# Block 1 of the opening: its four Y operands move from direct transposed matmuls with ACT copies to the steady-state make_y and DVE-transpose path

A Trainium2 kernel in raw Bass, reviewed for correctness before it was run.

## The reference

~~~python
import numpy as np
import jax
import jax.numpy as jnp
def _softmax(x, axis=-1):
    return jax.nn.softmax(x, axis=axis)
def _gelu(x):
    return jax.nn.gelu(x, approximate=True)
def _silu(x):
    return jax.nn.silu(x)
def _sigmoid(x):
    return jax.nn.sigmoid(x)
def _layernorm(x, axis=-1, eps=1e-05):
    m = jnp.mean(x, axis=axis, keepdims=True)
    v = jnp.var(x, axis=axis, keepdims=True)
    return (x - m) / jnp.sqrt(v + eps)
def _scatter_add(tgt, idx, src, axis=0):
    return tgt.at[idx].add(src)
def _segment_sum(src, seg, n):
    return jax.ops.segment_sum(src, seg, n)
kernel_name = 'mk_adaln_ffn_d1_seqx_r4_cbbf86'
def setup_inputs(seed: int=0):
    np.random.seed(seed)
    _w = jnp.asarray
    def _rec_inputs():
        import jax
        import jax.numpy as jnp
        _rk = jax.random.key(seed)
        x = -7.109e-05 + 0.9999 * jax.random.normal(jax.random.fold_in(_rk, 1), (64, 64, 1024), jnp.float32)
        _lenS = 64 - jax.random.randint(jax.random.fold_in(_rk, 7), (64,), 0, max(1, 64 // 4) + 1, jnp.int32)
        _lenS2 = 64 - jax.random.randint(jax.random.fold_in(_rk, 8), (64,), 0, max(1, 64 // 4) + 1, jnp.int32)
        itok_B_0_15 = jax.random.randint(jax.random.fold_in(_rk, 11), (64,), 0, 16, jnp.int32)
        return (x, itok_B_0_15)
    x, itok_B_0_15 = _rec_inputs()
    def _L0_cond_setup():
        import jax, jax.numpy as jnp
        import numpy as np
        B, C, T = (64, 64, 1024)
        S, D = (16, 64)
        key = jax.random.key(seed)
        k1, k2, k3 = jax.random.split(key, 3)
        x = jax.random.normal(k1, (B, C, T), dtype=jnp.float32)
        condition = jax.random.randint(k2, (B,), 0, S, dtype=jnp.int64)
        bound = float(np.sqrt(6.0 / C))
        weights = jax.random.uniform(k3, (S, C, D), dtype=jnp.float32, minval=-bound, maxval=bound)
        return {'x': x, 'condition': condition, 'weights': weights}
    _L0_cond_all = _L0_cond_setup()
    _L0_cond_in = {k: v for k, v in _L0_cond_all.items() if k in ('weights',)}
    del _L0_cond_all
    def _L0_ffn_setup():
        import jax, jax.numpy as jnp
        import numpy as np
        NUM_EXPERTS = 4
        HIDDEN = 1024
        RANK = 8
        ALPHA = 8.0
        SCALE = ALPHA / RANK
        key = jax.random.key(seed)
        ks = jax.random.split(key, 6)
        B, T, H, E, R = (4, 1024, HIDDEN, NUM_EXPERTS, RANK)
        x = jax.random.normal(ks[0], (B, T, H), dtype=jnp.float32)
        W_up = jax.random.normal(ks[1], (H, H), dtype=jnp.float32) / np.sqrt(H)
        gate_w = jax.random.normal(ks[2], (E, H), dtype=jnp.float32) / np.sqrt(H)
        expert_bias = jnp.zeros((E,), dtype=jnp.float32)
        lora_A = jax.random.normal(ks[3], (E, R, H), dtype=jnp.float32) / np.sqrt(H)
        lora_B = jax.random.normal(ks[4], (E, H, R), dtype=jnp.float32) * 0.01
        return {'x': x, 'W_up': W_up, 'gate_w': gate_w, 'expert_bias': expert_bias, 'lora_A': lora_A, 'lora_B': lora_B}
    _L0_ffn_all = _L0_ffn_setup()
    _L0_ffn_in = {k: v for k, v in _L0_ffn_all.items() if k in ('W_up', 'gate_w', 'expert_bias', 'lora_A', 'lora_B')}
    del _L0_ffn_all
    return {'x': x, 'itok_B_0_15': itok_B_0_15, 'L0_cond_weights': _L0_cond_in['weights'], 'L0_ffn_W_up': _L0_ffn_in['W_up'], 'L0_ffn_gate_w': _L0_ffn_in['gate_w'], 'L0_ffn_expert_bias': _L0_ffn_in['expert_bias'], 'L0_ffn_lora_A': _L0_ffn_in['lora_A'], 'L0_ffn_lora_B': _L0_ffn_in['lora_B']}
def reference(x, itok_B_0_15, L0_cond_weights, L0_ffn_W_up, L0_ffn_gate_w, L0_ffn_expert_bias, L0_ffn_lora_A, L0_ffn_lora_B):
    import jax
    import jax.numpy as jnp
    def _L0_cond_ref(x, condition, weights):
        import jax, jax.numpy as jnp
        import numpy as np
        B, C, T = (64, 64, 1024)
        S, D = (16, 64)
        W = weights[condition]
        return jnp.einsum('bct,bcd->bdt', x, W)
    def _L0_ffn_ref(x, W_up, gate_w, expert_bias, lora_A, lora_B):
        import jax, jax.numpy as jnp
        import numpy as np
        NUM_EXPERTS = 4
        HIDDEN = 1024
        RANK = 8
        ALPHA = 8.0
        SCALE = ALPHA / RANK
        B, T, H = x.shape
        E = gate_w.shape[0]
        x_flat = x.reshape(-1, H)
        logits = x_flat @ gate_w.T + expert_bias
        top1 = jnp.argmax(logits, axis=-1)
        one_hot = jax.nn.one_hot(top1, E, dtype=x_flat.dtype)
        base_out = jnp.einsum('bth,oh->bto', x, W_up)
        z = jnp.einsum('nh,erh->ner', x_flat, lora_A)
        d = jnp.einsum('ner,ehr->neh', z, lora_B) * SCALE
        delta = jnp.einsum('neh,ne->nh', d, one_hot)
        return base_out + delta.reshape(B, T, H)
    x = x + _L0_ffn_ref(_L0_cond_ref(x, itok_B_0_15, L0_cond_weights), L0_ffn_W_up, L0_ffn_gate_w, L0_ffn_expert_bias, L0_ffn_lora_A, L0_ffn_lora_B)
    return x
_drawn_inputs = setup_inputs
def setup_inputs(seed=0):
    import zlib
    import numpy as np
    out = dict(_drawn_inputs(seed))
    spreads = {'L0_ffn_expert_bias': (0.0, 0.1)}
    factors = {}
    for name, (base, spread) in spreads.items():
        noise = np.random.default_rng([zlib.crc32(name.encode()), seed]).standard_normal(out[name].shape)
        drawn = base * np.exp(spread * noise) if base else spread * noise
        out[name] = jnp.asarray(drawn.astype(out[name].dtype))
    for name, factor in factors.items():
        out[name] = (out[name] * factor).astype(out[name].dtype)
    return out
~~~

## The kernel before

This version passed the check below.

Parts that the change does not touch are left out, as marked.

~~~python
import concourse.bass as bass
from concourse import mybir
from contextlib import ExitStack
def adaln_ffn_kernel(
    nc: bass.Bass,
    x: bass.AP,
    cond_index: bass.AP,
    cond_weights: bass.AP,
    w_up: bass.AP,
    gate_w: bass.AP,
    expert_bias: bass.AP,
    lora_a: bass.AP,
    lora_b: bass.AP,
    out: bass.AP,
):
    fp32 = mybir.dt.float32
    fp32r = mybir.dt.float32r
    i32 = mybir.dt.int32
    ALU = mybir.AluOpType
    ACT = mybir.ActivationFunctionType
    AX = mybir.AxisListType
    B, C, T = x.shape
    S, _, D = cond_weights.shape
    O, _ = w_up.shape
    E, R, _ = lora_a.shape
    P = 128
    KC = T // P
    OC = O // P
    KH = KC // 2
    OH = OC // 2
    HALF = T // 2
    ER = E * R
    GC = E + ER
    BANK = 512
    QUARTER = BANK // 2
    STRIP = 32
    BLOCKS = B // 4
    WARM_UP = 62
    ROUTE_STEPS = 7
# ... lines 40 to 42 left out
    OPS = ["a11", "a12", "a22", "s1", "s2", "s4", "s3"]
    ROUTED = ["a11", "a12", "s2", "s3"]
    WIDE = BANK + GC
    ctx = ExitStack()
    with ctx:
        def sb(name, shape, dt):
            return ctx.enter_context(nc.sbuf_tensor(name, shape, dt))
        def banks(name, n):
            return ctx.enter_context(nc.psum_tensor(name, [P, n, BANK], fp32))
        def sem(name):
            return ctx.enter_context(nc.semaphore(name))
# ... lines 54 to 57 left out
        w_raw = raw.enter_context(nc.sbuf_tensor("w_raw", [P, OH, T], fp32))
# ... lines 59 to 81 left out
        t_sb = early.enter_context(nc.sbuf_tensor("t_sb", [P, OH, BANK], fp32))
        b12_sb = early.enter_context(nc.sbuf_tensor("b12_sb", [P, OH, BANK], fp32))
        lora_b4 = early.enter_context(nc.sbuf_tensor("lora_b4", [P, OC, 4, ER], fp32))
        lora_b_sb = early.enter_context(nc.sbuf_tensor("lora_b_sb", [P, E, OC, R], fp32))
        router_sb = early.enter_context(nc.sbuf_tensor("router_sb", [GC, T], fp32))
# ... lines 87 to 90 left out
        rebuilt_b22 = middle.enter_context(nc.sbuf_tensor("rebuilt_b22", [P, 2, 2, 2, QUARTER], fp32))
# ... lines 92 to 170 left out
        PAIRS = BLOCKS // 2 - 1
        LAST = BLOCKS - 1
        def in_pairs(eng, even, odd):
            even(2, 0)
            odd(3, 0, False)
            with eng.Fori(0, PAIRS - 2) as group:
                even(group * 2 + 4, group + 1)
                odd(group * 2 + 5, group + 1, False)
            even(LAST - 1, PAIRS - 1)
            odd(LAST, PAIRS - 1, True)
        SUM_AT = {5: 1, 6: 2, 3: 3, 7: 4}
        QUARTER_AT = {2: 1, 1: 2, 5: 3, 3: 4, 6: 5, 7: 6, 4: 7}
        FINE_AT = {5: 1, 7: 2, 6: 3, 4: 4}
        def sums(g, n):
            return 4 * g + SUM_AT[n]
        def quarters(g, n):
            return 7 * g + QUARTER_AT[n]
        def wide(ap):
            return ap.rearrange("q (a n) -> q a n", a=2)
        def x_part(par, t, half):
            return x_sb[:, 2 * par + t, half * BANK:(half + 1) * BANK]
        TURNED, HIGH, LOW = 1, 2, 3
        FORMED = 1
        WEIGHT_OF = {"b11": "a11", "b21": "a12", "b22": "s4", 1: "s1", 2: "s2", 3: "s3", 4: "a22"}
        BANK_OF = {("b21", 0): (bank_b, 0), ("b11", 0): (bank_y, 0), ("b12", 0): (y_ps, 1),
                   ("b22", 0): (bank_x, 0), "gate": (bank_y, 1), ("b11", 1): (y_ps, 1),
                   ("b21", 1): (bank_x, 1), ("b12", 1): (bank_y, 1), ("b22", 1): (bank_x, 0),
                   ("b11", 2): (bank_y, 1), ("b12", 2): (y_ps, 0), ("b22", 2): (bank_c, 0),
                   ("b11", 3): (y_ps, 0), ("b12", 3): (y_ps, 1), ("b22", 3): (y_ps, 1), "lora0": (bank_c, 0),
                   "lora1": (bank_b, 0), ("b21", 2): (y_ps, 1), ("b21", 3): (y_ps, 0)}
        LAST_TURNED = ("b21", 3)
        FIRST_Y = [(0, 1), (0, 0), (1, 0), (1, 1), (2, 0), (3, 0), (3, 1), (2, 1)]
        FIRST_Y_BANK = [(y_ps, 0), (y_ps, 0), (bank_x, 0), (y_ps, 0), (bank_c, 0), (bank_b, 0), (bank_c, 0), (bank_b, 0)]
        Y_AT = {name: n + 1 for n, name in enumerate(FIRST_Y)}
        def bank_of(name):
            bank, n = BANK_OF[name]
            return bank[:, n, :]
        def first_y_bank(t, h):
            bank, n = FIRST_Y_BANK[Y_AT[t, h] - 1]
            return bank[:, n, :]
        def by_k(ap):
            return ap.rearrange("q (k n) -> q k n", n=P)
        def t_place(k, c):
            return {1: t_sb[:, c, :], 2: b12_sb[:, c, :], 3: bank_of(("b11", c)), 4: bank_of(("b21", c))}[k]
        def strips(ap, j):
            return ap.rearrange("q (c j n) -> q j c n", j=4, n=STRIP)[:, j, :, :]
        def raw_slot(row):
            return row // OH * 2 + row % 2
        def low_sum(eng, k, c):
            eng.wait_ge(t_stage[k][c], HIGH)
            eng.tensor_tensor(turn_target(WEIGHT_OF[k], c, 1), by_k(t_place(k, c)),
                              turn_target(WEIGHT_OF[k], c, 0).bitcast(fp32), ALU.subtract).then_inc(t_stage[k][c], 1)
        def columns(ap, n):
            return ap[:, n * QUARTER:(n + 1) * QUARTER]
        def two(ap):
            return ap.rearrange("q (k n) -> q k n", k=2)
        QUARTER_SUM = {5: q_sum[5][:, :], 6: q_sum[6][:, :], 3: columns(a22_even, 1), 7: columns(a22_even, 0)}
        REBUILT = {(k, n): rebuilt_b22[:, k, n, :, :] for k in range(2) for n in range(2)}
        FINE_SUM = {5: REBUILT[0, 0], 7: REBUILT[0, 1], 6: REBUILT[1, 1], 4: REBUILT[1, 0]}
        def weight_quarter(part, k, n):
            return w_of["a22"][:, part, 2 * k:2 * k + 2, n * QUARTER:(n + 1) * QUARTER]
        def fine_weight(n, part):
            return weight_quarter(part, 0, 1) if n == 4 else w_q[n][:, part, :, :]
        def low_operand(eng, op, src, q):
            eng.wait_ge(high[op], q + 1)
            eng.tensor_tensor(hl[op][:, 1, :, :], by_k(src[:, :]), hl[op][:, 0, :, :].bitcast(fp32), ALU.subtract)\
               .then_inc(low[op], 1)
        def turn_target(op, c, part):
            at = c * P + (GC if op in ROUTED and c >= 2 else 0)
# ... lines 240 to 244 left out
        def add_s1(eng, q, second=a22):
            eng.wait_ge(y_summed, 4 * q + 4)
            eng.tensor_tensor(s1_sum[:, :], a21[:, :], second[:, :], ALU.add).then_inc(s1_added, 1)
        def add_s2(eng, q):
            eng.wait_ge(s1_added, q + 1)
            eng.tensor_tensor(s2_sum[:, :], s1_sum[:, :], a11[:, :], ALU.subtract).then_inc(s2_added, 1)
        def add_s3(eng, q):
            eng.wait_ge(s1_added, q + 1)
            eng.tensor_tensor(a21[:, :], a11[:, :], a21[:, :], ALU.subtract).then_inc(s3_added, 1)
        def add_s4(eng, q):
            eng.wait_ge(s2_added, q + 1)
            eng.wait_ge(low["a12"], q + 1)
            eng.tensor_tensor(a12[:, :], a12[:, :], s2_sum[:, :], ALU.subtract).then_inc(s4_added, 1)
        @block.sync
        def _(sp):
            def load_pair(q, par, t):
                for b in range(2):
                    rows = slice(b * C, (b + 1) * C)
                    index = sp.value_load(index_sb[0:1, bass.ds(4 * q + 2 * t + b, 1)], min_val=0, max_val=S - 1)
                    sp.dma_start(cond_pair[rows, 2 * par + t, b * D:(b + 1) * D],
                                 cond_weights[bass.ds(index, 1), :, :].rearrange("s c d -> (s c) d"))\
                       .then_inc(pair_loaded[2 * par + t], 16)
            def load_first_pair(q, t):
                sp.wait_ge(index_loaded, 16)
# ... lines 269 to 281 left out
            load_w_up(1)
            sp.dma_start(x_sb[:, 0, :], x_pairs[0]).then_inc(x_loaded[0], 16)
            load_first_pair(0, 0)
            load_w_up(5)
            load_w_up(2)
            load_w_up(6)
            load_first_pair(0, 1)
            sp.dma_start(x_sb[:, 1, :], x_pairs[1]).then_inc(x_loaded[1], 16)
            load_w_up(3)
            load_w_up(7)
            sp.dma_start(lora_b_sb[:, :, :, :], lora_b.rearrange("e (p j) r -> p e j r", p=P)).then_inc(lora_b_loaded, 16)
            load_first_pair(1, 0)
            sp.dma_start(x_sb[:, 2, :], x_pairs[2]).then_inc(x_loaded[2], 16)
            load_first_pair(1, 1)
            sp.dma_start(x_sb[:, 3, :], x_pairs[3]).then_inc(x_loaded[3], 16)
            def store(q, par, t, half):
                sp.dma_start(out_pairs[2 * q + t, :, half * BANK:(half + 1) * BANK], x_part(par, t, half))\
# ... lines 299 to 302 left out
            def store_first_tile(q, par):
                sp.wait_ge(c11_out, q + 1)
                store(q, par, 0, 0)
                sp.wait_ge(c12_out, q + 1)
# ... lines 307 to 437 left out
        def _(act):
# ... lines 439 to 444 left out
            def load_x(q, par, t):
                act.wait_ge(stored[t], 32 * (q - 1))
                act.dma_start(x_sb[:, 2 * par + t, :], x_pairs[2 * q + t]).then_inc(x_loaded[2 * par + t], 16)
            def move_first_y(t, h, to):
                act.wait_ge(y_done, Y_AT[t, h])
                act.activation(to[:, :], first_y_bank(t, h), ACT.Copy).then_inc(y_summed, 1)
            def round_operand(op, src, q, used):
                if used:
                    act.wait_ge(product_done[op], q)
                act.activation(hl[op][:, 0, :, :], src[:, :].rearrange("q (k n) -> q k n", n=P), ACT.Copy)\
                   .then_inc(high[op], 1)
            def round_a11(q, used):
                act.wait_ge(y_summed, 4 * q + 1)
                round_operand("a11", a11, q, used)
            def round_a12(q, used):
                act.wait_ge(y_summed, 4 * q + 2)
                round_operand("a12", a12, q, used)
            def round_a22(q, used):
                act.wait_ge(y_summed, 4 * q + 4)
                round_operand("a22", a22, q, used)
            def round_s1(q, used):
                act.wait_ge(s1_added, q + 1)
                round_operand("s1", s1_sum, q, used)
            def round_s2(q, used):
                act.wait_ge(s2_added, q + 1)
                round_operand("s2", s2_sum, q, used)
            def round_s4(q, used):
                act.wait_ge(s4_added, q + 1)
                round_operand("s4", a12, q, used)
            def round_s3(q, used):
                act.wait_ge(s3_added, q + 1)
                round_operand("s3", a21, q, used)
            def round_piece(b, c):
# ... lines 478 to 497 left out
            def copy_lora(h):
                act.wait_ge(lora_stage[h], TURNED)
                act.activation(lora_columns(lora_b_hl[:, :], h), bank_of(f"lora{h}").rearrange("q (j p) -> q j p", p=P),
                               ACT.Copy).then_inc(lora_stage[h], 1)
            def round_gate_difference():
                act.wait_ge(gate_stage, LOW)
                act.activation(gate_target("s3", 0), gate_diff[:, :, :], ACT.Copy).then_inc(gate_diff_high, 1)
            def move_first_z(src):
                act.wait_ge(z_turned, 1)
                act.activation(z_t[0][:, :], src, ACT.Copy).then_inc(z_ready, 1)
            def wait_all_turned():
                b, c = LAST_TURNED
                act.wait_ge(piece_stage[b][c], TURNED)
            def move_z(q, par, t, bank):
                act.wait_ge(z_turned, 2 * q + t + 1)
                if not (isinstance(q, int) and q == 0):
                    act.wait_ge(delta22 if t else delta12, q)
                act.activation(z_t[t][:, :], bank[:, 0:P], ACT.Copy).then_inc(z_ready, 1)
            act.wait_ge(ident_done, 1)
            act.activation(z_t[0][:, :], ident[:, :], ACT.Copy)
# ... lines 518 to 525 left out
            move_first_y(0, 1, a12)
            act.wait_ge(y_summed, Y_AT[0, 1])
            round_operand("a12", a12, 0, False)
            copy_b12(1)
            round_piece("b22", 1)
            move_first_y(0, 0, a11)
            round_gate_difference()
            round_sum(3, 0)
            act.wait_ge(y_summed, Y_AT[0, 0])
            round_operand("a11", a11, 0, False)
            copy_b12(2)
            round_sum(2, 1)
            round_piece("b11", 2)
            move_first_y(1, 0, a21)
            round_sum(3, 1)
            move_first_y(1, 1, a22)
            round_sum(4, 1)
            round_piece("b22", 2)
            round_lora()
            round_piece("b11", 3)
            copy_b12(3)
            round_sum(2, 2)
            round_sum(4, 0)
            round_piece("b22", 3)
            copy_lora(0)
            round_s2(0, False)
            copy_lora(1)
            round_sum(3, 3)
            round_sum(2, 3)
            round_piece("b21", 2)
            act.wait_ge(low["a11"], 1)
            act.wait_ge(s2_added, 1)
            act.wait_ge(s3_added, 1)
            move_first_y(2, 0, a11)
            round_sum(1, 1)
            round_sum(3, 2)
            round_piece("b21", 3)
            wait_all_turned()
            round_s3(0, False)
            round_s1(0, False)
            round_s4(0, False)
            round_sum(1, 3)
            round_sum(4, 2)
            act.wait_ge(y_summed, Y_AT[1, 1])
            round_operand("a22", a22, 0, False)
            act.wait_ge(s1_added, 1)
            act.wait_ge(low["s3"], 1)
            move_first_y(3, 0, a21)
            round_sum(1, 0)
            act.wait_ge(y_summed, Y_AT[2, 0])
            round_operand("a11", a11, 1, True)
            round_sum(4, 3)
            round_sum(1, 2)
            act.wait_ge(s1_added, 1)
            act.wait_ge(low["a22"], 1)
            move_first_y(3, 1, a22)
            move_first_z(y_ps[:, 1, 0:P])
            act.wait_ge(low["s4"], 1)
            move_first_y(2, 1, a12)
            move_z(0, 0, 1, chains[1][:, 1, :])
            act.wait_ge(y_summed, Y_AT[2, 1])
            round_operand("a12", a12, 1, True)
            act.wait_ge(y_summed, Y_AT[3, 1])
            round_operand("a22", a22, 1, True)
            def round_even_a22(q, g):
                act.wait_ge(y_summed, 4 * q + 4)
                if isinstance(g, int) and g == 0:
                    act.wait_ge(product_done["a22"], 2)
                else:
                    act.wait_ge(quarter_done, quarters(g - 1, 4))
                act.activation(hl["a22"][:, 0, :, :], by_k(a22_even[:, :]), ACT.Copy).then_inc(high["a22"], 1)
            def round_odd_a22(q, g):
                act.wait_ge(quarter_done, quarters(g, 2))
                act.activation(hl["a22"][:, 0, 2:4, :], two(columns(a22, 1)), ACT.Copy).then_inc(odd_high, 1)
            def round_quarter(n, g):
                act.wait_ge(quarter_sum, sums(g, n))
                act.activation(hl_q[n][:, 0, :, :], two(QUARTER_SUM[n]), ACT.Copy).then_inc(quarter_high, 1)
            def round_fine(n):
                act.wait_ge(fine_sum, FINE_AT[n])
                act.activation(fine_weight(n, 0), FINE_SUM[n], ACT.Copy).then_inc(fine_high, 1)
            def one(q):
                round_s1(q, True)
                round_s2(q, True)
                round_s4(q, True)
                round_s3(q, True)
                load_x(q + 1, 0, 0)
                load_x(q + 1, 0, 1)
                move_z(q, 1, 0, bank_c[:, 0, :])
                round_a11(q + 1, True)
                round_a12(q + 1, True)
                move_z(q, 1, 1, chains[0][:, 1, :])
            def even(q, g):
                round_s1(q, True)
                round_s2(q, True)
# ... lines 620 to 658 left out
        def _(pe):
            def wait_y_inputs(q, par):
                for t in range(2):
                    pe.wait_ge(x_loaded[2 * par + t], 8 * (q - par) + 16)
                    pe.wait_ge(pair_loaded[2 * par + t], 16 * (q - par) + 32)
                pe.wait_ge(y_summed, 4 * q)
                pe.wait_ge(c11_out, q)
            def make_y(q, par, t, bank):
                for d in range(2):
                    for j in range(4):
# ... lines 669 to 676 left out
            def make_both_y(q, par, pair):
                make_y(q, par, 0, pair)
                make_y(q, par, 1, y_ps)
            def make_first_y(t, h):
                pe.wait_ge(x_loaded[t], 16)
                pe.wait_ge(pair_loaded[t], 32)
                for k in range(KH):
                    mm = pe.matmul(first_y_bank(t, h)[:, k * P:(k + 1) * P],
# ... lines 685 to 700 left out
            def turn_lora(h):
                pe.wait_ge(lora_b_copied, 3)
                for j in range(OH):
                    mm = pe.transpose(bank_of(f"lora{h}")[:, j * P:(j + 1) * P],
                                      lora_b4[:, h * OH + j, :, :].rearrange("p n q -> p (n q)"), ident[:, :])
                mm.then_inc(lora_stage[h], 1)
            def wait_piece_read(b, c):
                if b == "b11":
# ... lines 709 to 724 left out
            def multiply_half(op, n, bank, fresh):
                pe.wait_ge(low[op], 1)
                cols = slice(QUARTER + GC, WIDE) if n else slice(0, QUARTER + GC)
                dst = bank[:, n, 0:QUARTER] if n else bank[:, 0, 0:QUARTER + GC]
# ... lines 729 to 735 left out
            def multiply(op, q, bank, fresh, ahead_of_last=None):
                pe.wait_ge(low[op], q + 1)
                w = w_of[op]
                if op in ROUTED:
# ... lines 740 to 764 left out
            def delta11_of(q, pair):
                pe.wait_ge(z_ready, 2 * q + 1)
                add_delta_pair(0, pair).then_inc(delta11, 1)
            def delta12_of(q):
                add_delta(0, bank_c[:, 0, :], lora_b_hl[:, BANK:O]).then_inc(delta12, 1)
            def last_product(q, chain):
                pe.wait_ge(u3_out, q + 1)
                multiply("a22", q, chain, False)
            def second_delta(q, chain):
                pe.wait_ge(z_ready, 2 * q + 2)
                add_delta_pair(1, chain).then_inc(delta21, 1)
                pe.wait_ge(p5_out, q + 1)
                add_delta(1, bank_b[:, 0, :], lora_b_hl[:, BANK:O]).then_inc(delta22, 1)
            def first_delta22():
                pe.wait_ge(p5_out, 1)
                add_delta(1, bank_b[:, 0, :], lora_b_hl[:, BANK:O]).then_inc(delta22, 1)
            def first_delta21():
                add_delta_pair(1, bank_x).then_inc(delta21, 1)
            def turn_second_z(q, pair):
                turn_z(pair[:, 1, 0:P], q, 1)
            def third_product(q, pair):
                pe.wait_ge(low["s4"], q + 1)
                for k in range(KH):
                    if k == KH - 1:
                        pe.wait_ge(y_summed, 4 * q + 6)
                        turn_second_z(q, pair)
                    for a, b in ((0, 0), (0, 1), (1, 0)):
                        mm = pe.matmul(bank_c[:, 0, :], hl["s4"][:, a, k, :], w_of["s4"][:, b, k, 0:BANK],
                                       start=(k == 0 and a + b == 0), stop=(k == KH - 1 and a == 1))
                mm.then_inc(product_done["s4"], 1)
                delta12_of(q)
            def warm_up(n, bank):
# ... lines 797 to 817 left out
            wait_piece_read("b12", 1)
            turn("b11", 2)
            wait_y_moved(0, 0)
            turn("b12", 2)
            turn("b22", 2)
            wait_piece_read("b22", 1)
            make_first_y(1, 0)
            wait_piece_read("b12", 2)
            make_first_y(1, 1)
            wait_piece_read("b11", 0)
            wait_pieces("b21", 0)
            pe.wait_ge(gate_stage, LOW)
            multiply_half("a12", 0, bank_y, True)
            wait_y_moved(1, 1)
            turn("b11", 3)
            wait_piece_read("b11", 1)
            turn("b12", 3)
            wait_y_moved(1, 0)
            wait_pieces("b11", 0)
            pe.wait_ge(gate_stage, LOW)
            multiply_half("a11", 0, bank_x, True)
            wait_piece_read("b12", 3)
            turn("b22", 3)
            wait_piece_read("b22", 2)
            turn_lora(0)
            wait_piece_read("b21", 1)
            wait_pieces("b11", 1)
            multiply_half("a11", 1, bank_x, True)
            wait_piece_read("b21", 0)
            turn_lora(1)
            pe.wait_ge(lora_stage[0], HIGH)
            make_first_y(2, 0)
            wait_piece_read("b22", 3)
            turn("b21", 2)
            pe.wait_ge(lora_stage[1], HIGH)
            make_first_y(3, 0)
            wait_sums(2, 0)
            pe.wait_ge(p1_out, 1)
            multiply_half("s2", 0, bank_x, False)
            wait_piece_read("b11", 3)
            turn("b21", 3)
            wait_y_moved(2, 0)
            make_first_y(3, 1)
            wait_sums(2, 1)
            multiply_half("s2", 1, bank_x, False)
            wait_piece_read("b11", 2)
            wait_pieces("b21", 1)
            multiply_half("a12", 1, bank_y, True)
            wait_sums(3, 0)
            pe.wait_ge(gate_diff_low, 1)
            pe.wait_ge(u2_out, 1)
            multiply_half("s3", 0, bank_x, False)
            wait_y_moved(3, 0)
            make_first_y(2, 1)
            wait_sums(3, 1)
            multiply_half("s3", 1, bank_x, False)
            wait_piece_read("b21", 2)
            turn_z(y_ps[:, 1, 0:P], 0, 0)
            wait_y_moved(3, 1)
            wait_pieces("b22", 0)
            wait_pieces("b22", 1)
            multiply("s4", 0, bank_c, True)
            delta11_of(0, bank_y)
            delta12_of(0)
            wait_y_moved(2, 1)
            wait_sums(1, 0)
            wait_sums(1, 1)
            multiply("s1", 0, bank_b, True)
            pe.wait_ge(c11_out, 1)
            turn_second_z(0, bank_y)
            wait_sums(4, 0)
            wait_sums(4, 1)
            last_product(0, bank_x)
            pe.wait_ge(z_ready, 2)
            first_delta22()
            pe.wait_ge(z_ready, 2)
            first_delta21()
            def one(q):
                chain, pair = chains[1], chains[0]
                pe.wait_ge(c11_out, q)
                multiply("a11", q, chain, True)
                pe.wait_ge(c21_out, q)
                multiply("a12", q, pair, True)
                pe.wait_ge(c12_out, q)
                multiply("a22", q, bank_c, True)
                pe.wait_ge(p1_out, q + 1)
                multiply("s2", q, chain, False)
                pe.wait_ge(p4_out, q)
                turn_z(bank_c[:, 0, 0:P], q, 0)
                pe.wait_ge(c22_out, q)
                multiply("s1", q, bank_b, True)
                delta11_of(q, pair)
                pe.wait_ge(u2_out, q + 1)
                multiply("s3", q, chain, False, lambda: wait_y_inputs(q + 1, 0))
                make_both_y(q + 1, 0, pair)
                third_product(q, pair)
                pe.wait_ge(u3_out, q + 1)
                second_delta(q, chain)
            def even(q, g):
                chain, pair = chains[0], chains[1]
                pe.wait_ge(c11_out, q)
                multiply("a11", q, chain, True)
                pe.wait_ge(c21_out, q)
# ... lines 921 to 928 left out
                pe.wait_ge(u2_out, q + 1)
                multiply("s3", q, chain, False, lambda: wait_y_inputs(q + 1, 1))
                make_both_y(q + 1, 1, pair)
                third_product(q, pair)
# ... lines 933 to 943 left out
            def q2(g):
                pe.wait_ge(low["a22"], g + 3)
                quarter(bank_b, True, hl["a22"][:, :, 2:4, :], w_of["a22"][:, :, 2:4, 0:QUARTER])
            def q3(g):
# ... lines 948 to 955 left out
            def first_quarters(q, g, chain, pair):
                pe.wait_ge(c11_out, q)
                multiply("a11", q, chain, True)
                pe.wait_ge(c22_out, q)
# ... lines 960 to 974 left out
            def odd(q, g, closing):
# ... lines 976 to 981 left out
                multiply("s1", q, bank_b, True)
                pe.wait_ge(y_summed, 4 * q + 4)
                turn_z(y_ps[:, 1, 0:P], q, 0)
                pe.wait_ge(quarter_out, quarters(g, 6))
# ... lines 986 to 997 left out
            def last_columns(n):
                dst, cols = y_ps[:, n, 0:QUARTER], slice(n * QUARTER, (n + 1) * QUARTER)
                for k in range(KH):
                    for a, b in ((0, 0), (0, 1), (1, 0)):
                        mm = pe.matmul(dst, hl["s4"][:, a, k, :], w_of["s4"][:, b, k, cols],
                                       start=(k == 0 and a + b == 0), stop=False, skip_group_check=True)
                pe.wait_ge(z_ready, 2 * LAST + 1)
                add_delta(0, dst, lora_b_hl[:, BANK + n * QUARTER:BANK + (n + 1) * QUARTER]).then_inc(delta12, 1)
            def close(q, g, chain, pair):
                pe.wait_ge(y_summed, 4 * q + 4)
                turn_z(y_ps[:, 1, 0:P], q, 0)
                pe.wait_ge(low["s4"], q + 1)
                last_columns(0)
                delta11_of(q, pair)
# ... lines 1012 to 1027 left out
        def _(dve):
# ... lines 1029 to 1094 left out
            def low_z(n, bank):
                dve.wait_ge(route_step, ROUTE_STEPS * n + 6)
                dve.tensor_tensor(z_parts[:, 1:4:2, :], twice(z_sel_of(bank)), z_parts[:, 0:4:2, :], ALU.subtract)\
                   .then_inc(route_step, 1)
            def route(q, par, t, used=True):
                n = 2 * q + t
                bank = chains[par if t else 1 - par]
# ... lines 1102 to 1112 left out
            def after_p1(q, par):
                dve.wait_ge(product_done["a11"], q + 1)
                dve.tensor_tensor(partial[:, :], chains[par][:, 0, QUARTER:QUARTER + GC], bias_sb[:, :], ALU.add)
                add_pair(chains[par], par, 0, 0).then_inc(p1_out, 1)
            def score_p2(q, par):
                dve.wait_ge(product_done["a12"], q + 1)
# ... lines 1119 to 1123 left out
            def after_p4(q, par):
                dve.wait_ge(product_done["a22"], q + 1)
                add_bank(bank_c, par, 1, 0).then_inc(p4_out, 1)
            def after_p6(q, par):
                dve.wait_ge(product_done["s2"], q + 1)
                add_pair(chains[par], par, 0, 1).then_inc(u2_out, 1)
            def after_p5(q, par):
                dve.wait_ge(product_done["s1"], q + 1)
                dve.wait_ge(u2_out, q + 1)
                add_bank(bank_b, par, 0, 1).then_inc(p5_out, 1)
            def after_delta11(q, par):
                dve.wait_ge(delta11, q + 1)
                add_pair(chains[1 - par], par, 0, 0).then_inc(c11_out, 1)
            def score_p7(q, par):
                dve.wait_ge(product_done["s3"], q + 1)
                score(chains[par], bias_sb)
            def add_p7(q, par):
                add_pair(chains[par], par, 1, 1).then_inc(u3_out, 1)
            def after_p7(q, par):
                score_p7(q, par)
                add_p7(q, par)
            def after_delta12(q, par):
                dve.wait_ge(delta12, q + 1)
                dve.wait_ge(p5_out, q + 1)
                add_bank(bank_c, par, 0, 1).then_inc(c12_out, 1)
            def after_delta21(q, par):
                dve.wait_ge(delta21, q + 1)
                add_pair(chains[par], par, 1, 0).then_inc(c21_out, 1)
            def after_delta22(q, par):
                dve.wait_ge(delta22, q + 1)
                dve.wait_ge(u3_out, q + 1)
                add_bank(bank_b, par, 1, 1).then_inc(c22_out, 1)
            dve.memset(zeros[:, :], 0.0).then_inc(zeros_done, 1)
            low_piece("b21", 0)
# ... lines 1158 to 1176 left out
            form_sum(2, 2)
            low_piece("b22", 2)
            low_piece("b11", 3)
            form_sum(1, 3)
            low_sum(dve, 4, 0)
            form_sum(2, 3)
            low_piece("b22", 3)
            form_sum(3, 3)
            dve.wait_ge(bias_loaded, 16)
            dve.wait_ge(const_done, E)
            after_p1(0, 0)
            form_sum(3, 2)
            low_sum(dve, 3, 3)
            low_sum(dve, 2, 2)
            low_piece("b21", 2)
            low_sum(dve, 3, 2)
            low_gate_difference()
            low_piece("b21", 3)
            form_sum(4, 2)
            after_p6(0, 0)
            form_sum(4, 3)
            low_sum(dve, 4, 2)
            score_p2(0, 0)
            route(0, 0, 0, False)
            low_sum(dve, 1, 1)
            low_sum(dve, 1, 3)
            low_sum(dve, 1, 0)
            low_sum(dve, 1, 2)
            low_sum(dve, 4, 3)
            after_p7(0, 0)
            low_operand(dve, "a11", a11, 1)
            after_delta11(0, 0)
            route(0, 0, 1)
            after_p5(0, 0)
            after_delta12(0, 0)
            after_delta22(0, 0)
            after_delta21(0, 0)
            low_operand(dve, "a12", a12, 1)
            low_operand(dve, "a22", a22, 1)
            def turn_y(q, t, h, to, bank):
                if to is a12:
                    dve.wait_ge(low["s4"], q)
                elif to is a21:
                    dve.wait_ge(low["s3"], q)
                dve.wait_ge(y_done, 4 * q + 2 * t + 2)
                for b in range(2):
                    turned = dve.transpose(
                        to[:, :].rearrange("p (k b d n) -> p b d k n", k=KH, b=2, d=2)[:, b, :, :, :],
                        bank[:, b, :].rearrange("p (d h k n) -> p h d k n", d=2, h=2, k=KH)[:, h, :, :, :])
                turned.then_inc(y_summed, 1)
            def turn_first_tile(q, bank):
                turn_y(q, 0, 0, a11, bank)
                turn_y(q, 0, 1, a12, bank)
            def turn_second_tile(q, last):
                turn_y(q, 1, 0, a21, y_ps)
                turn_y(q, 1, 1, last, y_ps)
            def rebuild(k, n):
                dve.tensor_tensor(REBUILT[k, n], weight_quarter(0, k, n).bitcast(fp32),
                                  weight_quarter(1, k, n).bitcast(fp32), ALU.add).then_inc(rebuilt, 1)
            def low_fine(n):
                dve.wait_ge(fine_high, FINE_AT[n])
                dve.tensor_tensor(fine_weight(n, 1), FINE_SUM[n], fine_weight(n, 0).bitcast(fp32), ALU.subtract)\
                   .then_inc(fine_low, 1)
            def one(q):
                after_p1(q, 1)
                low_operand(dve, "s1", s1_sum, q)
                low_operand(dve, "s2", s2_sum, q)
                after_p2(q, 1)
                after_p4(q, 1)
                low_operand(dve, "s4", a12, q)
                low_operand(dve, "s3", a21, q)
                after_p6(q, 1)
                dve.wait_ge(lora_stage[1], HIGH)
                dve.wait_ge(t_stage[1][0], LOW)
                dve.wait_ge(t_stage[1][2], LOW)
                rebuild(0, 0)
                rebuild(0, 1)
                after_p5(q, 1)
                after_delta11(q, 1)
                rebuild(1, 0)
                rebuild(1, 1)
                score_p7(q, 1)
                route(q, 1, 1)
                turn_first_tile(q + 1, chains[0])
                add_p7(q, 1)
                low_operand(dve, "a11", a11, q + 1)
                turn_second_tile(q + 1, a22_even)
# ... lines 1264 to 1268 left out
            def low_even_a22(g):
                dve.wait_ge(high["a22"], g + 3)
                dve.tensor_tensor(hl["a22"][:, 1, :, :], by_k(a22_even[:, :]), hl["a22"][:, 0, :, :].bitcast(fp32),
                                  ALU.subtract).then_inc(low["a22"], 1)
            def low_odd_a22(g):
                dve.wait_ge(odd_high, g + 1)
# ... lines 1275 to 1381 left out
_INS = ['x', 'itok_B_0_15', 'L0_cond_weights', 'L0_ffn_W_up', 'L0_ffn_gate_w', 'L0_ffn_expert_bias',
        'L0_ffn_lora_A', 'L0_ffn_lora_B']
def kernel(**inputs):
# ... lines 1385 to 1390 left out
    for name in _INS:
        a = _np.ascontiguousarray(inputs[name])
        arrays[f"in_{name}_dram"] = a
        args.append(nc.dram_tensor(f"in_{name}_dram", a.shape, _mybir.dt.from_np(a.dtype), kind="ExternalInput").ap())
    args.append(nc.dram_tensor("out_dram", inputs['x'].shape, _mybir.dt.float32, kind="ExternalOutput").ap())
# ... lines 1396 to 1399 left out
~~~

## The change

The opening used to compute transposed Y operands for blocks 0 and 1 with `make_first_y`, parking block 1's quarters in `bank_c` and `bank_b` while weights were still being prepared. This version keeps that path for block 0 only. Block 1 is made as later blocks are: `make_y` fills `bank_y` and `y_ps`, and DVE turns them into `a11`, `a12`, `a21` and `a22`. The second z of block 0 moves to `y_ps`, so that `bank_y` is free for Y, and DVE's block 0 epilogue is interleaved with the new turns.

~~~diff
--- before.py
+++ after.py
@@ -198,10 +198,10 @@
                    ("b11", 2): (bank_y, 1), ("b12", 2): (y_ps, 0), ("b22", 2): (bank_c, 0),
                    ("b11", 3): (y_ps, 0), ("b12", 3): (y_ps, 1), ("b22", 3): (y_ps, 1), "lora0": (bank_c, 0),
                    "lora1": (bank_b, 0), ("b21", 2): (y_ps, 1), ("b21", 3): (y_ps, 0)}
         LAST_TURNED = ("b21", 3)
-        FIRST_Y = [(0, 1), (0, 0), (1, 0), (1, 1), (2, 0), (3, 0), (3, 1), (2, 1)]
-        FIRST_Y_BANK = [(y_ps, 0), (y_ps, 0), (bank_x, 0), (y_ps, 0), (bank_c, 0), (bank_b, 0), (bank_c, 0), (bank_b, 0)]
+        FIRST_Y = [(0, 1), (0, 0), (1, 0), (1, 1)]
+        FIRST_Y_BANK = [(y_ps, 0), (y_ps, 0), (bank_x, 0), (y_ps, 0)]
         Y_AT = {name: n + 1 for n, name in enumerate(FIRST_Y)}
         def bank_of(name):
             bank, n = BANK_OF[name]
             return bank[:, n, :]
@@ -552,12 +552,8 @@
             copy_lora(1)
             round_sum(3, 3)
             round_sum(2, 3)
             round_piece("b21", 2)
-            act.wait_ge(low["a11"], 1)
-            act.wait_ge(s2_added, 1)
-            act.wait_ge(s3_added, 1)
-            move_first_y(2, 0, a11)
             round_sum(1, 1)
             round_sum(3, 2)
             round_piece("b21", 3)
             wait_all_turned()
@@ -567,27 +563,16 @@
             round_sum(1, 3)
             round_sum(4, 2)
             act.wait_ge(y_summed, Y_AT[1, 1])
             round_operand("a22", a22, 0, False)
-            act.wait_ge(s1_added, 1)
-            act.wait_ge(low["s3"], 1)
-            move_first_y(3, 0, a21)
             round_sum(1, 0)
-            act.wait_ge(y_summed, Y_AT[2, 0])
-            round_operand("a11", a11, 1, True)
             round_sum(4, 3)
             round_sum(1, 2)
-            act.wait_ge(s1_added, 1)
-            act.wait_ge(low["a22"], 1)
-            move_first_y(3, 1, a22)
             move_first_z(y_ps[:, 1, 0:P])
-            act.wait_ge(low["s4"], 1)
-            move_first_y(2, 1, a12)
-            move_z(0, 0, 1, chains[1][:, 1, :])
-            act.wait_ge(y_summed, Y_AT[2, 1])
-            round_operand("a12", a12, 1, True)
-            act.wait_ge(y_summed, Y_AT[3, 1])
-            round_operand("a22", a22, 1, True)
+            move_z(0, 0, 1, y_ps[:, 1, :])
+            round_a11(1, True)
+            round_a12(1, True)
+            round_a22(1, True)
             def round_even_a22(q, g):
                 act.wait_ge(y_summed, 4 * q + 4)
                 if isinstance(g, int) and g == 0:
                     act.wait_ge(product_done["a22"], 2)
@@ -844,21 +829,15 @@
             wait_pieces("b11", 1)
             multiply_half("a11", 1, bank_x, True)
             wait_piece_read("b21", 0)
             turn_lora(1)
-            pe.wait_ge(lora_stage[0], HIGH)
-            make_first_y(2, 0)
             wait_piece_read("b22", 3)
             turn("b21", 2)
-            pe.wait_ge(lora_stage[1], HIGH)
-            make_first_y(3, 0)
             wait_sums(2, 0)
             pe.wait_ge(p1_out, 1)
             multiply_half("s2", 0, bank_x, False)
             wait_piece_read("b11", 3)
             turn("b21", 3)
-            wait_y_moved(2, 0)
-            make_first_y(3, 1)
             wait_sums(2, 1)
             multiply_half("s2", 1, bank_x, False)
             wait_piece_read("b11", 2)
             wait_pieces("b21", 1)
@@ -866,28 +845,32 @@
             wait_sums(3, 0)
             pe.wait_ge(gate_diff_low, 1)
             pe.wait_ge(u2_out, 1)
             multiply_half("s3", 0, bank_x, False)
-            wait_y_moved(3, 0)
-            make_first_y(2, 1)
             wait_sums(3, 1)
             multiply_half("s3", 1, bank_x, False)
             wait_piece_read("b21", 2)
             turn_z(y_ps[:, 1, 0:P], 0, 0)
-            wait_y_moved(3, 1)
+            pe.wait_ge(lora_stage[0], HIGH)
             wait_pieces("b22", 0)
             wait_pieces("b22", 1)
             multiply("s4", 0, bank_c, True)
             delta11_of(0, bank_y)
             delta12_of(0)
-            wait_y_moved(2, 1)
+            pe.wait_ge(lora_stage[1], HIGH)
             wait_sums(1, 0)
             wait_sums(1, 1)
             multiply("s1", 0, bank_b, True)
-            pe.wait_ge(c11_out, 1)
-            turn_second_z(0, bank_y)
             wait_sums(4, 0)
             wait_sums(4, 1)
+            turn_second_z(0, y_ps)
+            for t in range(2):
+                pe.wait_ge(x_loaded[2 + t], 16)
+                pe.wait_ge(pair_loaded[2 + t], 32)
+            pe.wait_ge(c11_out, 1)
+            make_y(1, 1, 0, bank_y)
+            pe.wait_ge(z_ready, 2)
+            make_y(1, 1, 1, y_ps)
             last_product(0, bank_x)
             pe.wait_ge(z_ready, 2)
             first_delta22()
             pe.wait_ge(z_ready, 2)
@@ -1203,17 +1186,8 @@
             low_sum(dve, 1, 0)
             low_sum(dve, 1, 2)
             low_sum(dve, 4, 3)
             after_p7(0, 0)
-            low_operand(dve, "a11", a11, 1)
-            after_delta11(0, 0)
-            route(0, 0, 1)
-            after_p5(0, 0)
-            after_delta12(0, 0)
-            after_delta22(0, 0)
-            after_delta21(0, 0)
-            low_operand(dve, "a12", a12, 1)
-            low_operand(dve, "a22", a22, 1)
             def turn_y(q, t, h, to, bank):
                 if to is a12:
                     dve.wait_ge(low["s4"], q)
                 elif to is a21:
@@ -1229,8 +1203,22 @@
                 turn_y(q, 0, 1, a12, bank)
             def turn_second_tile(q, last):
                 turn_y(q, 1, 0, a21, y_ps)
                 turn_y(q, 1, 1, last, y_ps)
+            after_delta11(0, 0)
+            route(0, 0, 1)
+            dve.wait_ge(low["a11"], 1)
+            dve.wait_ge(s3_added, 1)
+            turn_first_tile(1, chains[1])
+            after_p5(0, 0)
+            low_operand(dve, "a11", a11, 1)
+            dve.wait_ge(low["a22"], 1)
+            turn_second_tile(1, a22)
+            low_operand(dve, "a12", a12, 1)
+            after_delta21(0, 0)
+            after_delta22(0, 0)
+            after_delta12(0, 0)
+            low_operand(dve, "a22", a22, 1)
             def rebuild(k, n):
                 dve.tensor_tensor(REBUILT[k, n], weight_quarter(0, k, n).bitcast(fp32),
                                   weight_quarter(1, k, n).bitcast(fp32), ALU.add).then_inc(rebuilt, 1)
             def low_fine(n):
~~~

## The check

The check is the build for the chip, then a run in the instruction-level simulator with its race detector on. The run must end, and the outputs must be finite and agree with the reference within bounds. The ways it can end:

A. it passes
B. a data race: two accesses to the same memory (SBUF, PSUM or DRAM) that nothing orders, a PSUM bank conflict among them
C. a semaphore race: a wait that different increments can meet, or an increment or clear that is not ordered with a wait and can change what the wait sees
D. deadlock or hang: instructions wait on each other for ever, whether the build finds the cycle, the simulator stops, or the run times out
E. NaN or inf turns up in an output or on the way
F. wrong values: finite, but they differ from the reference by more than the check allows
G. a read of memory that was never written or still holds another tile's data, or an access out of bounds
H. the build refuses the kernel: no space, an operand or instruction that the hardware rules do not allow, or a check of the builder such as low-precision accumulation
I. the chip stops the program with an error

## The review, before the run

**PSUM reuse, the largest risk.**
- `bank_y`: `make_y(1, 1, 0, bank_y)` now overwrites both banks, including the score columns of p2. `score_p2`, `route(0, 0, 0)` and `after_delta11` read them. All three are on DVE, and the last increments `c11_out`, which PE waits for first. The next writer is `multiply("a11", 1, bank_y, True)`. It needs `low["a11"]` at 2, which DVE raises after both transposes of `turn_first_tile`.
- `y_ps` bank 0 holds sum 4 of column 3 in place, through `t_place(4, 3)`. `wait_sums(4, 1)` stands before `turn_second_z(0, y_ps)` and `make_y(1, 1, 1, y_ps)`.
- `y_ps` bank 1 holds the first z. PE passed `z_ready` 1 in `delta11_of` before writing the second z there, and waits for `z_ready` 2 before Y overwrites that. The next Y in `y_ps` waits for `y_summed` 8.
- `bank_c` and `bank_b`: `wait_y_moved(3, 1)` and `wait_y_moved(2, 1)` become waits on `lora_stage[0]` and `lora_stage[1]` at HIGH, before s4 and s1 start there.
- `bank_x`: `route(0, 0, 1)` must finish before `last_product`. `turn_second_z` depends on that route and still comes first.

**Least trusted place: `lora_b_hl`.** The explicit `lora_stage[1]` wait now follows `delta11_of(0, bank_y)` and `delta12_of(0)`, which read `lora_b_hl`. Both still follow a wait for `z_ready` 1. ACT raises that in `move_first_z`, well after `copy_lora(1)` in its own order. The Trainium skill's page on PSUM states that ScalarE's queue is strict FIFO. The passing version already relies on a later completion covering an earlier one: `turn_y` increments only on its second transpose. `wait_sums(3, 1)` adds a second chain, through `round_sum(3, 3)`.

**SBUF operands overwritten by DVE.**
- `a11`: explicit `low["a11"]` and `s3_added`. The dropped `s2_added` wait follows from `after_p6`, whose s2 product needed the rounded s2.
- `a12`: `turn_y` waits for `low["s4"]` 1. `a21`: it waits for `low["s3"]` 1.
- `a22`: explicit `low["a22"]` 1. The `add_s1` read is covered through `low["s3"]`, since `add_s3` follows `s1_added`.
- `s1_sum`: block 1's `add_s1` needs `y_summed` 8. PE made that Y after the s1 product, so the old low part has been taken.
- High and low operand tiles keep `product_done[op]` at 1, through `used=True`.

**Counts.**
- `y_done`: four first quarters give 4. The steady state adds 4 per block, so the two `make_y` calls give 6 and 8. `turn_y` waits for 6 and 8.
- `y_summed`: ACT adds 4, then DVE adds 5 to 8 in the order a11, a12, a21, a22. `round_a11(1)`, `round_a12(1)` and `round_a22(1)` wait for 5, 6 and 8.
- The handover between engines is ordered: PE's `wait_y_moved(1, 1)` precedes `make_y`, whose `y_done` DVE waits for. No wait can be met by a mixture of unordered increments.
- Inputs: `x_loaded[2 + t]` 16 and `pair_loaded[2 + t]` 32 equal what `wait_y_inputs(1, 1)` would ask.

**Deadlock walk.** DVE: delta11, route, first turn (`y_done` 6), p5, low a11, second turn (`y_done` 8), low a12, deltas 21, 22, 12, low a22. PE: s4, deltas, s1, second z, Y tile 0, `z_ready` 2, Y tile 1, a22 product, delta22 (`p5_out`), delta21. ACT: first z, second z, then the three roundings. Every wait points to an earlier item. The a22 rounding waits for `last_product`, which needs only block 0 data. SP's initial loads for block 1 are issued before any store.

**Epilogue order.** `c12_out` now comes last. PE in `one(1)` and the visible first-tile stores wait on their semaphores by name. `after_delta12` and `after_delta22` retain their self-waits on `p5_out` and `u3_out`.

**Layout and build.** Parity 1, `bank_y` and `y_ps` match `make_both_y` from `even`. `turn_second_tile(1, a22)` matches `add_s1`'s default. All visible uses of removed `Y_AT` keys are gone, and `turn_y` is defined before its new calls.

Chances: A 86, B 6, C 2, D 2, E 0.5, F 1.5, G 1, H 1, I 0.
Forecast: A.

## The result

The version passed the check. It also gave the right result on a Trainium2 chip.

## Why

The version passed the build, the simulator with its race detector, and a Trainium2 run. No variant with a wait left out was run, so every slip below is reasoned from the code and marked "not run".

**The second z in `y_ps`.** `turn_second_z(0, y_ps)` writes `y_ps[:, 1, 0:P]`, where the first z stood. PE has already passed `pe.wait_ge(z_ready, 2 * q + 1)` in `delta11_of(0, bank_y)`, and ACT raises that count in `move_first_z`, so the first z has been read. Next, `make_y(1, 1, 1, y_ps)` overwrites the second z. The new `pe.wait_ge(z_ready, 2)` just before it holds PE until `move_z(0, 0, 1, y_ps[:, 1, :])` has finished. Without that line PE could write the bank while ACT reads it (not run).

**Sum 4 in the same tensor.** `t_place(4, 3)` is bank 0 of `y_ps`. `wait_sums(4, 1)` stands before both new writers of `y_ps`. DVE's `low_sum(dve, 4, 3)` also precedes `after_delta11` and `route(0, 0, 1)` in DVE order.

**Y in `bank_y`.** `make_y(1, 1, 0, bank_y)` follows `pe.wait_ge(c11_out, 1)`. `after_delta11` raises that count, and DVE's earlier readers of `bank_y`, `score_p2` and `route(0, 0, 0)`, come before it in DVE order. The next writer is `multiply("a11", 1, bank_y, True)`. It waits for `low["a11"]` at 2, and DVE raises that after `turn_first_tile(1, chains[1])`.

**`bank_c` and `bank_b`.** The old guards went with the quarters that used these banks. What remains in them is the turned LoRA data, and the new waits for `lora_stage[0]` and `lora_stage[1]` at HIGH stand before the s4 and s1 products. Simply deleting the old waits would have removed the explicit guard against overwriting data that ACT still had to copy (not run).

**Operand tiles.** DVE now writes what ACT used to write.
- `a11` has the waits for `low["a11"]` at 1 and `s3_added` at 1. The old `s2_added` wait is implied: `after_p6` waited for the s2 product, which needed s2 rounded.
- `turn_y` waits for `low["s4"]` at 1 for `a12` and `low["s3"]` at 1 for `a21`.
- `a22` has `dve.wait_ge(low["a22"], 1)`. `add_s1`, which also reads it, is covered by `low["s3"]`, since `add_s3` waits for `s1_added`.

**Counts.** With q = 1, `turn_y` waits for `y_done` 6 and 8. Four first quarters give 4, and two per `make_y` meets both; the increment inside `make_y` is among the lines left out. `y_summed` gets 1 to 4 from ACT and 5 to 8 from DVE. PE's `wait_y_moved(1, 1)` comes before `make_y`, so the two ranges cannot mix. `round_a11(1, True)`, `round_a12(1, True)` and `round_a22(1, True)` wait for 5, 6 and 8.

**No cycle.** In ACT order, `move_z` comes before `round_a22(1, True)`. In PE order, the wait for `z_ready` 2 comes before `make_y(1, 1, 1, y_ps)`. DVE's second-tile turn, which gives `y_summed` 8, waits for that `make_y`. With `move_z` after `round_a22`, ACT would wait for DVE, DVE for PE and PE for ACT (not run).

**Not settled.** The bodies of `turn_z`, `wait_sums` and `wait_y_moved`, most of `wait_piece_read` and any gpsimd block are left out. Waits inside them may cover places that look bare, or double the ones quoted here. Nothing shown says whether the change is faster.

## On a chip

A simulator pass is not a chip run, and the Trainium skill's page "PSUM — Partial Sum Buffer" says the hardware neither arbitrates nor stalls when two engines touch one bank and quadrant at once: it reports an error, and data can be wrong. For this version the chip run gave the right result, which closes that question for the run reported; that it holds at every timing rests on the waits in the code.

## The review in hindsight

The forecast was right. The deciding step was to list the last reader of each reused bank and match it to a wait ahead of the new writer: `c11_out` for `bank_y`, `z_ready` 1 and 2 for bank 1 of `y_ps`, and `lora_stage` at HIGH for `bank_c` and `bank_b`. The operand list, the `y_done` and `y_summed` counts and the deadlock walk then addressed SBUF overwrites, mixed increments and cycles.

One argument was weaker than it sounded. For `lora_b_hl` the review says "`wait_sums(3, 1)` adds a second chain, through `round_sum(3, 3)`". `round_sum(3, 3)` also runs on ACT after `copy_lora(1)`, just as `move_first_z` does. Both chains therefore rest on the same premise, that a later ACT increment covers an earlier ACT write, and the second adds no independent support. The comparison with `turn_y` concerns DVE, not ACT. The run with the race detector accepted the ordering, so the conclusion stood.

## What to carry to other kernels

When a scratch use of a PSUM bank is removed, look at what its waits also guarded: the earlier tenant of that bank may still need a wait before the next writer; here the change gave the turned LoRA data explicit ones. When the writer of an operand moves to another engine, list all readers of the old value again and find for each a wait or an implied chain on the new engine. Where two engines increment one semaphore, show that no wait can be met by different increments, for instance because the first engine's share is complete before the second can begin. Two chains that run through the same engine's order count as one argument.
